# A change to a kernel

A Trainium2 kernel in raw Bass. Each change is traced through the code before it is run; then its result is given, and at the end why.

## The inputs

From the reference program:

~~~python
kernel_name = 'mk_dlrm_tower_d1_rec_r8_d1d704'
~~~

The reference program's inputs, by name, type and shape:

~~~text
dense_ctx: float32 [1024, 16]
ids: int32 [1024, 39]
tbl_0: float32 [1250, 16]
tbl_1: float32 [12500, 16]
tbl_2: float32 [1250, 16]
tbl_3: float32 [12500, 16]
tbl_4: float32 [12500, 16]
tbl_5: float32 [12500, 16]
tbl_6: float32 [125000, 16]
tbl_7: float32 [1000, 16]
tbl_8: float32 [1250, 16]
tbl_9: float32 [12500, 16]
tbl_10: float32 [1000, 16]
tbl_11: float32 [1000, 16]
tbl_12: float32 [125000, 16]
tbl_13: float32 [1250, 16]
tbl_14: float32 [12500, 16]
tbl_15: float32 [125000, 16]
tbl_16: float32 [12500, 16]
tbl_17: float32 [1250, 16]
tbl_18: float32 [12500, 16]
tbl_19: float32 [1000, 16]
tbl_20: float32 [12500, 16]
tbl_21: float32 [1250, 16]
tbl_22: float32 [125000, 16]
tbl_23: float32 [1000, 16]
tbl_24: float32 [1250, 16]
tbl_25: float32 [125000, 16]
tbl_26: float32 [1250, 16]
tbl_27: float32 [12500, 16]
tbl_28: float32 [12500, 16]
tbl_29: float32 [125000, 16]
tbl_30: float32 [12500, 16]
tbl_31: float32 [12500, 16]
tbl_32: float32 [12500, 16]
tbl_33: float32 [1000, 16]
tbl_34: float32 [1250, 16]
tbl_35: float32 [1000, 16]
tbl_36: float32 [1250, 16]
tbl_37: float32 [1250, 16]
tbl_38: float32 [12500, 16]
W_top1: float32 [272, 512]
b_top1: float32 [512]
W_top2: float32 [512, 256]
b_top2: float32 [256]
W_top3: float32 [256, 1]
L0_rec_W1: float32 [128, 39, 39]
L0_rec_b1: float32 [128]
L0_rec_W2: float32 [128, 128, 39]
L0_rec_b2: float32 [128]
~~~

## The kernel

This version passes the check below.

~~~python
from contextlib import ExitStack
import numpy as np
import concourse.bass as bass
from concourse import mybir
from concourse.alu_op_type import AluOpType as ALU
ACT = mybir.ActivationFunctionType
F32 = mybir.dt.float32
F32R = mybir.dt.float32r
I32 = mybir.dt.int32
P = 128
B, M, D = 1024, 39, 16
S = 128
CTX = 16
F1, F2 = 512, 256
BLOCKS = B // P
QUARTERS = 4
DT = D // QUARTERS
N = DT * P
TILES = BLOCKS * QUARTERS
PAIRS = 2 * TILES
SHIFTS = (M + 1) // 2
SC = 3
K1 = SC * M
C1 = -(-SHIFTS // SC)
LAST_ROWS = (SHIFTS - SC * (C1 - 1)) * M
MB = 4
MA = 12
MD = M - MA
D_BANKS = -(-MD // MB)
A_BANKS = -(-MA // MB)
ORDER = "DDADDADDAD"
EARLY = 1
SLOTS = len(ORDER)
TILE_SLOTS = 2 * SLOTS
RING = 3
assert ORDER.count("D") == D_BANKS and ORDER.count("A") == A_BANKS
BK_ACC1, BK_T = 6, 7
STT_PER_PAIR = 2 * MD + 2
ACT_PER_PAIR = 2 * MA
ADDS_PER_PAIR = A_BANKS + 3
LOOKUPS_FIRST = 22
LOOKUPS_PER_PAIR = 5
GROUPS = ((0, 512), (512, 896), (896, 1024))
def fields(kind, j):
    if kind == "D":
        return range(MB * j, min(MB * j + MB, MD))
    return range(MD + MB * j, min(MD + MB * j + MB, M))
def bank_order():
    slots = [[("A", 0, a) for a in range(A_BANKS)] + [("A", 1, a) for a in range(EARLY)]]
    for p in range(PAIRS):
        d = a = 0
        for kind in ORDER:
            if kind == "D":
                slots.append([("D", p, d)])
                d += 1
            else:
                ahead, bank = divmod(EARLY + a, A_BANKS)
                slots.append([("A", p + 1 + ahead, bank)] if p + 1 + ahead < PAIRS else [])
                a += 1
    return slots
BANK_SLOTS = bank_order()
BANKS = [bank for banks in BANK_SLOTS for bank in banks]
NTH = {bank: n for n, bank in enumerate(BANKS)}
def stt_count(p, j):
    return p * STT_PER_PAIR + 2 * sum(len(fields("D", k)) for k in range(j + 1)) + 2 * (j == D_BANKS - 1)
def act_count(p, j):
    return p * ACT_PER_PAIR + 2 * sum(len(fields("A", k)) for k in range(j + 1))
def layer1_step(p, s):
    slot = SLOTS * p + s
    if slot <= C1:
        return 1, slot
    t, k = divmod(slot - 9, TILE_SLOTS)
    t += 2
    return (t, k // 2) if t < TILES and k % 2 == 0 and k // 2 <= C1 and slot >= 9 else None
def turn_step(p, s):
    t = p // 2 + 2
    return t if p % 2 == 0 and s == 4 and t < TILES else None
def block_step(p, s):
    return p // 8 - 1 if p % 8 == 0 and p and s == 6 else None
MLP_AT = {}
for g, tile in ((0, 17), (1, 29)):
    for c, s in enumerate((0, 6, 10, 14)):
        MLP_AT[TILE_SLOTS * tile + s] = (g, 1, c)
    for c, s in enumerate((0, 6)):
        MLP_AT[TILE_SLOTS * (tile + 1) + s] = (g, 2, c)
    MLP_AT[TILE_SLOTS * (tile + 1) + 10] = (g, 3, 0)
def mlp_step(p, s):
    return MLP_AT.get(SLOTS * p + s)
def staging_uses():
    uses = [("turn", 0), ("turn", 1), ("expand", 0, C1 - 1)]
    for p in range(PAIRS):
        for s in range(SLOTS):
            if (step := layer1_step(p, s)) and step[1] < C1:
                uses.append(("expand", *step))
            if (t := turn_step(p, s)) is not None:
                uses.append(("turn", t))
            if (i := block_step(p, s)) is not None:
                uses.append(("sums", i))
            if step := mlp_step(p, s):
                uses.append(("mlp", *step))
    uses.append(("sums", BLOCKS - 1))
    return {use: n for n, use in enumerate(uses)}
STAGED = staging_uses()
STAGING = list(STAGED)
MLP_STEPS = [use[1:] for use in STAGING if use[0] == "mlp"]
def cin_tower(nc, tables, ids, w1a, w1b, fold, w2, b2, sel, ident, wt1, wt1c, bt1, wt2, bt2, wt3, ctx_t, out):
    with ExitStack() as stack:
        def sb(name, shape, dt=F32):
            return stack.enter_context(nc.sbuf_tensor(name, shape, dt))
        def sem(name):
            return stack.enter_context(nc.semaphore(name))
        ps = stack.enter_context(nc.psum_tensor("ps", [P, 8, N], F32))
        ids_sb = sb("ids_sb", [P, BLOCKS, M], I32)
        e = sb("e", [P, BLOCKS, M * D])
        e_hl = sb("e_hl", [P, 2 * M, D])
        x0t = sb("x0t", [2 * M, 2, N], F32R)
        sel_st = sb("sel_st", [2 * M, C1, K1])
        sel_r = sb("sel_r", [2 * M, C1, K1], F32R)
        ident_sb = sb("ident_sb", [P, P])
        w1_sb = sb("w1_sb", [K1, C1, S])
        w1b_sb = sb("w1b_sb", [K1, C1, S])
        fold_sb = sb("fold_sb", [K1, C1, M])
        b2_sb = sb("b2_sb", [P, S])
        w2_st = sb("w2_st", [P, M * S])
        w2h = sb("w2h", [P, M * S], F32R)
        w2l = sb("w2l", [P, M * S], F32R)
        z1 = sb("z1", [P, 2, N])
        z1_last = sb("z1_last", [P, N])
        x1 = sb("x1", [S, 2, N])
        x1h = sb("x1h", [S, 2, N], F32R)
        x1l = sb("x1l", [S, 2, N], F32R)
        fy = sb("fy", [P, 2, 2, MA, S])
        fsum = sb("fsum", [P, 2, 2, S])
        acc = sb("acc", [P, 2, S])
        p2 = sb("p2", [P, 2, S])
        p2s = sb("p2s", [P, S])
        xs = sb("xs", [S, 2 * P])
        xt = sb("xt", [S, P])
        p1 = sb("p1", [S, B])
        p2t = sb("p2t", [S, B])
        bt1_sb = sb("bt1_sb", [P, F1 // P])
        bt2_sb = sb("bt2_sb", [P, F2 // P])
        wt1_sb = sb("wt1_sb", [P, 2, F1])
        wt1c_sb = sb("wt1c_sb", [CTX, F1])
        wt2_sb = sb("wt2_sb", [P, F1 // P, F2])
        wt3_sb = sb("wt3_sb", [P, F2 // P])
        ctx_sb = sb("ctx_sb", [CTX, B])
        hid1 = sb("hid1", [P, F1 // P, N])
        hid2 = sb("hid2", [P, F2 // P, N])
        y_sb = sb("y_sb", [1, B])
        s_ids = sem("s_ids")
        s_ids_all = sem("s_ids_all")
        s_sel = sem("s_sel")
        s_w1 = sem("s_w1")
        s_w2 = sem("s_w2")
        s_const = sem("s_const")
        s_mlpw = sem("s_mlpw")
        s_look = [sem(f"s_look{i}") for i in range(BLOCKS)]
        s_eh = sem("s_eh")
        s_el = sem("s_el")
        s_selr = sem("s_selr")
        s_w2h = sem("s_w2h")
        s_w2l = sem("s_w2l")
        s_w1sum = sem("s_w1sum")
        s_fold = sem("s_fold")
        s_w1ok = sem("s_w1ok")
        s_full = sem("s_full")
        s_x0t = sem("s_x0t")
        s_rep0 = sem("s_rep0")
        s_ones = sem("s_ones")
        s_z1 = sem("s_z1")
        s_mm1 = sem("s_mm1")
        s_x1h = sem("s_x1h")
        s_x1 = sem("s_x1")
        s_x1l = sem("s_x1l")
        s_y = sem("s_y")
        s_stt = sem("s_stt")
        s_fy = sem("s_fy")
        s_fsum = sem("s_fsum")
        s_p1 = sem("s_p1")
        s_p2s = sem("s_p2s")
        s_p2t = sem("s_p2t")
        s_hid = sem("s_hid")
        s_tail_mm = sem("s_tail_mm")
        s_tail = sem("s_tail")
        s_out = sem("s_out")
        constants = ((ident_sb[:], ident), (b2_sb[:], b2))
        mlp_weights = ((wt1_sb[:], wt1), (wt1c_sb[:], wt1c), (wt2_sb[:], wt2), (wt3_sb[:], wt3), (bt1_sb[:], bt1),
                       (bt2_sb[:], bt2), (ctx_sb[:], ctx_t))
        def emb(p, sub, m):
            d = DT * ((p // 2) % QUARTERS) + 2 * (p % 2) + sub
            return e[:, p // 8, m * D + d:m * D + d + 1]
        def y_bank(n, sub, width):
            return ps[:, 2 * (n % RING) + sub, 0:width]
        def drained(n):
            kind, p, j = BANKS[n]
            return (s_stt, stt_count(p, j)) if kind == "D" else (s_fy, act_count(p, j))
        def z1_of(t, v):
            return z1_last if v == C1 - 1 else z1[:, v % 2, :]
        def p1_ops(t):
            return 3 * t - -(-t // QUARTERS)
        with nc.Block() as block:
            @block.sync
            def _(sp):
                sp.dma_start(ids_sb[:, 0, :], ids[0:P, :]).then_inc(s_ids, 16)
                sp.dma_start(sel_st[:], sel).then_inc(s_sel, 16)
                sp.dma_start(ids_sb[:, 1:BLOCKS, :],
                             ids[P:B, :].rearrange("(t p) m -> p t m", p=P)).then_inc(s_ids_all, 16)
                for dst, src in ((w1_sb[:], w1a), (w1b_sb[:], w1b), (fold_sb[:], fold)):
                    sp.dma_start(dst, src).then_inc(s_w1, 16)
                for dst, src in constants:
                    sp.dma_start(dst, src).then_inc(s_const, 16)
                sp.dma_start(w2_st[:], w2).then_inc(s_w2, 16)
                for dst, src in mlp_weights:
                    sp.dma_start(dst, src).then_inc(s_mlpw, 16)
                sp.wait_ge(s_tail, 7)
                sp.dma_start(out, y_sb[:]).then_inc(s_out, 16)
                sp.wait_ge(s_out, 16)
            @block.gpsimd
            def _(pool):
                def look_up(n):
                    i, m = divmod(n, M)
                    nc.gpsimd.indirect_dma_start(
                        e[:, i, m * D:(m + 1) * D], None, tables[m], bass.IndirectOffsetOnAxis(ids_sb[:, i, m:m + 1], 0)
                    ).then_inc(s_look[i], 16)
                def added(p, k, j, out, a, b):
                    pool.wait_ge(s_fy, act_count(p, j))
                    if k:
                        pool.wait_ge(s_fsum, ADDS_PER_PAIR * p + k)
                    nc.gpsimd.tensor_tensor(out, a, b, ALU.add).then_inc(s_fsum, 1)
                def first_fields(p):
                    f = fy[:, p % 2, :, 0, :]
                    added(p, 0, 0, f, f, b2_sb[:].rearrange("p (o s) -> p o s", o=1).to_broadcast([P, 2, S]))
                def more_fields(p, j):
                    f, more = fy[:, p % 2, :, 0:4, :], fy[:, p % 2, :, MB * j:MB * (j + 1), :]
                    added(p, j, j, f, f, more)
                    if j == A_BANKS - 2:
                        added(p, j + 1, j, fy[:, p % 2, :, 0:2, :], fy[:, p % 2, :, 0:2, :], fy[:, p % 2, :, 2:4, :])
                def last_fields(p):
                    h, j = p % 2, A_BANKS - 1
                    last = MB * j
                    added(p, j + 1, j, fy[:, h, :, last:last + 2, :], fy[:, h, :, last:last + 2, :],
                          fy[:, h, :, last + 2:last + 4, :])
                    added(p, j + 2, j, fy[:, h, :, 0:2, :], fy[:, h, :, 0:2, :], fy[:, h, :, last:last + 2, :])
                    if p >= 2:
                        pool.wait_ge(s_stt, stt_count(p - 2, 0))
                    added(p, j + 3, j, fsum[:, h, :, :], fy[:, h, :, 0, :], fy[:, h, :, 1, :])
                def position_sum(t):
                    i, q = divmod(t, QUARTERS)
                    n, mine = p1_ops(t), p1[:, i * P:(i + 1) * P]
                    pool.wait_ge(s_x1, t + 1)
                    if t:
                        pool.wait_ge(s_p1, n)
                    nc.gpsimd.tensor_tensor(xs[:], x1[:, t % 2, 0:2 * P], x1[:, t % 2, 2 * P:4 * P],
                                            ALU.add).then_inc(s_p1, 1)
                    pool.wait_ge(s_p1, n + 1)
                    nc.gpsimd.tensor_tensor(xt[:] if q else mine, xs[:, 0:P], xs[:, P:2 * P], ALU.add).then_inc(s_p1, 1)
                    if q:
                        pool.wait_ge(s_p1, n + 2)
                        nc.gpsimd.tensor_tensor(mine, mine, xt[:], ALU.add).then_inc(s_p1, 1)
                pool.wait_ge(s_ids, 16)
                for n in range(M):
                    look_up(n)
                pool.wait_ge(s_ids_all, 16)
                for n in range(M, M + LOOKUPS_FIRST):
                    look_up(n)
                pool.wait_ge(s_const, 16 * len(constants))
                first_fields(0)
                for j in range(1, A_BANKS - 1):
                    more_fields(0, j)
                last_fields(0)
                position_sum(0)
                first_fields(1)
                n = M + LOOKUPS_FIRST
                for p in range(PAIRS):
                    share = LOOKUPS_PER_PAIR + (p < 6)
                    for j in range(1, A_BANKS):
                        step = share * j // A_BANKS - share * (j - 1) // A_BANKS
                        for k in range(n, min(n + step, BLOCKS * M)):
                            look_up(k)
                        n += step
                        if p + 1 < PAIRS:
                            more_fields(p + 1, j) if j < A_BANKS - 1 else last_fields(p + 1)
                    if p % 2 == 0 and p // 2 + 1 < TILES:
                        position_sum(p // 2 + 1)
                    step = share - share * (A_BANKS - 1) // A_BANKS
                    for k in range(n, min(n + step, BLOCKS * M)):
                        look_up(k)
                    n += step
                    if p + 2 < PAIRS:
                        first_fields(p + 2)
            @block.scalar
            def _(act):
                def scaled_fields(p, j):
                    nth = NTH["A", p, j]
                    if j == 0 and p >= 2:
                        act.wait_ge(s_fsum, ADDS_PER_PAIR * (p - 1))
                    act.wait_ge(s_y, nth + 1)
                    for k, m in enumerate(fields("A", j)):
                        for sub in range(2):
                            nc.scalar.activation(fy[:, p % 2, sub, m - MD, :], ps[:, 2 * (nth % RING) + sub, k * S:(k + 1) * S],
                                                 ACT.Copy, scale=emb(p, sub, m)).then_inc(s_fy, 1)
                def turned(t):
                    act.wait_ge(s_full, STAGED["turn", t] + 1)
                    if t >= 2:
                        act.wait_ge(s_mm1, C1 * (t - 1))
                    nc.scalar.activation(x0t[:, t % 2, :], ps[0:2 * M, BK_T, :], ACT.Copy).then_inc(s_x0t, 1)
                def square(t, v):
                    k = C1 * t + v
                    if t == 0 and v < C1 - 1:
                        act.wait_ge(s_rep0, v + 1)
                        src = ps[0:K1, v, :]
                    else:
                        act.wait_ge(s_full, STAGED["expand", t, v] + 1)
                        src = ps[0:K1, BK_T, :]
                    if k >= 2:
                        act.wait_ge(s_mm1, k - 1)
                    if k == C1 - 1:
                        act.wait_ge(s_ones, 1)
                    rows = SC * M if v < C1 - 1 else LAST_ROWS
                    nc.scalar.activation(z1_of(t, v)[0:rows], src[0:rows], ACT.Square).then_inc(s_z1, 1)
                def first_layer(t):
                    act.wait_ge(s_mm1, C1 * (t + 1))
                    if t >= 2:
                        act.wait_ge(s_y, NTH["D", 2 * (t - 2) + 1, D_BANKS - 1] + 1)
                    nc.scalar.activation(x1h[:, t % 2, :], ps[:, BK_ACC1, :], ACT.Relu).then_inc(s_x1h, 1)
                    if t >= 2:
                        act.wait_ge(s_p1, p1_ops(t - 1))
                    nc.scalar.activation(x1[:, t % 2, :], ps[:, BK_ACC1, :], ACT.Relu, scale=0.5).then_inc(s_x1, 1)
                def high_part(i):
                    act.wait_ge(s_look[i], 16 * M)
                    if i:
                        act.wait_ge(s_full, STAGED["turn", QUARTERS * i - 1] + 1)
                    nc.scalar.activation(e_hl[:, 0:M, :].bitcast(F32R), e[:, i, :].rearrange("p (m d) -> p m d", d=D),
                                         ACT.Copy).then_inc(s_eh, 1)
                def sums_turned(i):
                    act.wait_ge(s_full, STAGED["sums", i] + 1)
                    nc.scalar.activation(p2t[:, i * P:(i + 1) * P], ps[:, BK_T, 0:P], ACT.Copy).then_inc(s_p2t, 1)
                def mlp(g, layer, c):
                    lo, hi = GROUPS[g]
                    n = hi - lo
                    act.wait_ge(s_full, STAGED["mlp", g, layer, c] + 1)
                    if layer == 1:
                        nc.scalar.activation(hid1[:, c, 0:n], ps[:, BK_T, 0:n], ACT.Relu,
                                             bias=bt1_sb[:, c:c + 1]).then_inc(s_hid, 1)
                    elif layer == 2:
                        nc.scalar.activation(hid2[:, c, 0:n], ps[:, BK_T, 0:n], ACT.Relu,
                                             bias=bt2_sb[:, c:c + 1]).then_inc(s_hid, 1)
                    else:
                        nc.scalar.activation(y_sb[:, lo:hi], ps[0:1, BK_T, 0:n], ACT.Copy).then_inc(s_hid, 1)
                act.wait_ge(s_sel, 16)
                nc.scalar.activation(sel_r[:], sel_st[:], ACT.Copy).then_inc(s_selr, 1)
                act.wait_ge(s_fold, 1)
                nc.scalar.activation(w1_sb[0:M, 0, :], ps[0:M, BK_ACC1, 0:S], ACT.Copy).then_inc(s_w1ok, 1)
                act.wait_ge(s_w2, 16)
                nc.scalar.activation(w2h[:], w2_st[:], ACT.Copy, scale=0.5).then_inc(s_w2h, 1)
                high_part(0)
                turned(0)
                turned(1)
                for v in range(C1):
                    square(0, v)
                first_layer(0)
                for _, p, j in BANK_SLOTS[0]:
                    scaled_fields(p, j)
                for p in range(PAIRS):
                    for s in range(SLOTS):
                        if step := layer1_step(p, s):
                            if step[1] < C1:
                                square(*step)
                            else:
                                first_layer(step[0])
                        if (t := turn_step(p, s)) is not None:
                            turned(t)
                        if (i := block_step(p, s)) is not None:
                            sums_turned(i)
                        if step := mlp_step(p, s):
                            mlp(*step)
                        for kind, q, j in BANK_SLOTS[1 + SLOTS * p + s]:
                            if kind == "A":
                                scaled_fields(q, j)
                        if p % 8 == 3 and s == 5 and p // 8 + 1 < BLOCKS:
                            high_part(p // 8 + 1)
                sums_turned(BLOCKS - 1)
                lo, hi = GROUPS[2]
                n = hi - lo
                for c in range(F1 // P):
                    act.wait_ge(s_tail_mm, c + 1)
                    nc.scalar.activation(hid1[:, c, 0:n], ps[:, c, 0:n], ACT.Relu, bias=bt1_sb[:, c:c + 1]).then_inc(s_tail, 1)
                for c in range(F2 // P):
                    act.wait_ge(s_tail_mm, F1 // P + c + 1)
                    nc.scalar.activation(hid2[:, c, 0:n], ps[:, F1 // P + c, 0:n], ACT.Relu,
                                         bias=bt2_sb[:, c:c + 1]).then_inc(s_tail, 1)
                act.wait_ge(s_tail_mm, F1 // P + F2 // P + 1)
                nc.scalar.activation(y_sb[:, lo:hi], ps[0:1, BK_ACC1, 0:n], ACT.Copy).then_inc(s_tail, 1)
            @block.vector
            def _(dve):
                def low_part(i):
                    dve.wait_ge(s_eh, i + 1)
                    nc.vector.tensor_tensor(e_hl[:, M:2 * M, :], e[:, i, :].rearrange("p (m d) -> p m d", d=D),
                                            e_hl[:, 0:M, :], ALU.subtract).then_inc(s_el, 1)
                def first_layer_low(t):
                    dve.wait_ge(s_x1, t + 1)
                    nc.vector.scalar_tensor_tensor(x1l[:, t % 2, :], ps[:, BK_ACC1, :], 0.0, x1h[:, t % 2, :], ALU.max,
                                                   ALU.subtract).then_inc(s_x1l, 1)
                nc.vector.memset(z1_last[:], 1.0).then_inc(s_ones, 1)
                dve.wait_ge(s_w1, 3 * 16)
                nc.vector.tensor_tensor(w1_sb[:], w1_sb[:], w1b_sb[:], ALU.add).then_inc(s_w1sum, 1)
                low_part(0)
                dve.wait_ge(s_w2h, 1)
                nc.vector.scalar_tensor_tensor(w2l[:], w2_st[:], 0.5, w2h[:], ALU.mult, ALU.subtract).then_inc(s_w2l, 1)
                first_layer_low(0)
                for p in range(PAIRS):
                    n = p * STT_PER_PAIR
                    for j in range(D_BANKS):
                        nth = NTH["D", p, j]
                        dve.wait_ge(s_y, nth + 1)
                        for k, m in enumerate(fields("D", j)):
                            for sub in range(2):
                                if m == 0:
                                    dve.wait_ge(s_fsum, ADDS_PER_PAIR * (p + 1))
                                if n >= 2:
                                    dve.wait_ge(s_stt, n - 1)
                                y = ps[:, 2 * (nth % RING) + sub, k * S:(k + 1) * S]
                                nc.vector.scalar_tensor_tensor(
                                    acc[:, sub, :] if m < MD - 1 else y, y, emb(p, sub, m),
                                    acc[:, sub, :] if m else fsum[:, p % 2, sub, :], ALU.mult, ALU.add).then_inc(s_stt, 1)
                                n += 1
                        if p % 2 == 0 and j == (3 if p else 5) and p // 2 + 1 < TILES:
                            first_layer_low(p // 2 + 1)
                        if p % 8 == 3 and j == 5 and p // 8 + 1 < BLOCKS:
                            low_part(p // 8 + 1)
                    for sub in range(2):
                        x2 = ps[:, 2 * (nth % RING) + sub, k * S:(k + 1) * S]
                        dve.wait_ge(s_stt, n - 1)
                        if p % 8 == 0:
                            if p:
                                dve.wait_ge(s_p2s, p // 8)
                            nc.vector.tensor_scalar(p2[:, sub, :], x2, 0.0, None, ALU.max).then_inc(s_stt, 1)
                        else:
                            nc.vector.scalar_tensor_tensor(p2[:, sub, :], x2, 0.0, p2[:, sub, :], ALU.max,
                                                           ALU.add).then_inc(s_stt, 1)
                        n += 1
                    if p % 8 == 7:
                        dve.wait_ge(s_stt, n)
                        if p > 8:
                            dve.wait_ge(s_full, STAGED["sums", p // 8 - 1] + 1)
                        nc.vector.tensor_tensor(p2s[:], p2[:, 0, :], p2[:, 1, :], ALU.add).then_inc(s_p2s, 1)
            @block.tensor
            def _(pe):
                def staging(use):
                    if STAGED[use]:
                        kind, *at = STAGING[STAGED[use] - 1]
                        if kind == "turn":
                            pe.wait_ge(s_x0t, at[0] + 1)
                        elif kind == "expand":
                            pe.wait_ge(s_z1, C1 * at[0] + at[1] + 1)
                        elif kind == "sums":
                            pe.wait_ge(s_p2t, at[0] + 1)
                        else:
                            pe.wait_ge(s_hid, MLP_STEPS.index(tuple(at)) + 1)
                def turn(t):
                    pe.wait_ge(s_el, t // QUARTERS + 1)
                    staging(("turn", t))
                    for d in range(DT):
                        mm = nc.tensor.transpose(ps[0:2 * M, BK_T, d * P:(d + 1) * P],
                                                 e_hl[:, :, DT * (t % QUARTERS) + d], ident_sb[:])
                    mm.then_inc(s_full, 1)
                def expand(t, v):
                    if v == 0:
                        pe.wait_ge(s_x0t, t + 1)
                    if t == 0 and v < C1 - 1:
                        nc.tensor.matmul(ps[0:K1, v, :], sel_r[:, v, :], x0t[:, t % 2, :], start=True,
                                         stop=True).then_inc(s_rep0, 1)
                    else:
                        staging(("expand", t, v))
                        nc.tensor.matmul(ps[0:K1, BK_T, :], sel_r[:, v, :], x0t[:, t % 2, :], start=True,
                                         stop=True).then_inc(s_full, 1)
                def layer1(t, v):
                    k = C1 * t + v
                    if v == 0 and t:
                        pe.wait_ge(s_x1l, t)
                    pe.wait_ge(s_z1, k + 1)
                    rows = K1 if v < C1 - 1 else LAST_ROWS + 1
                    nc.tensor.matmul(ps[:, BK_ACC1, :], w1_sb[0:rows, v, :], z1_of(t, v)[0:rows], start=(v == 0),
                                     stop=(v == C1 - 1)).then_inc(s_mm1, 1)
                def layer1_at(t, v):
                    if v < C1:
                        expand(t, v)
                    if v:
                        layer1(t, v - 1)
                def layer2(nth):
                    kind, p, j = BANKS[nth]
                    t, half, mine = p // 2, p % 2, fields(kind, j)
                    if half == 0 and kind == "A" and j == 0:
                        pe.wait_ge(s_x1l, t + 1)
                    if nth >= RING:
                        pe.wait_ge(*drained(nth - RING))
                    cols = slice(mine.start * S, mine.stop * S)
                    for sub in range(2):
                        at = slice((2 * half + sub) * P, (2 * half + sub + 1) * P)
                        y = y_bank(nth, sub, len(mine) * S)
                        nc.tensor.matmul(y, x1h[:, t % 2, at], w2h[:, cols], start=True, stop=False)
                        nc.tensor.matmul(y, x1h[:, t % 2, at], w2l[:, cols], start=False, stop=False)
                        mm = nc.tensor.matmul(y, x1l[:, t % 2, at], w2h[:, cols], start=False, stop=True)
                    mm.then_inc(s_y, 1)
                def sums(i):
                    pe.wait_ge(s_p2s, i + 1)
                    staging(("sums", i))
                    nc.tensor.transpose(ps[:, BK_T, 0:P], p2s[:], ident_sb[:]).then_inc(s_full, 1)
                def mlp(g, layer, c):
                    lo, hi = GROUPS[g]
                    f, y = slice(c * P, (c + 1) * P), ps[:, BK_T, 0:hi - lo]
                    if layer == 1:
                        if c == 0:
                            pe.wait_ge(s_mlpw, 16 * len(mlp_weights))
                            pe.wait_ge(s_p2t, hi // P)
                            pe.wait_ge(s_p1, p1_ops(QUARTERS * hi // P))
                        terms = [(wt1_sb[:, 0, f], p1[:, lo:hi]), (wt1_sb[:, 1, f], p2t[:, lo:hi]),
                                 (wt1c_sb[:, f], ctx_sb[:, lo:hi])]
                    elif layer == 2:
                        pe.wait_ge(s_hid, 7 * g + 4)
                        terms = [(wt2_sb[:, k, f], hid1[:, k, 0:hi - lo]) for k in range(F1 // P)]
                    else:
                        pe.wait_ge(s_hid, 7 * g + 6)
                        y = ps[0:1, BK_T, 0:hi - lo]
                        terms = [(wt3_sb[:, k:k + 1], hid2[:, k, 0:hi - lo]) for k in range(F2 // P)]
                    staging(("mlp", g, layer, c))
                    for k, (w, x) in enumerate(terms):
                        mm = nc.tensor.matmul(y, w, x, start=(k == 0), stop=(k == len(terms) - 1))
                    mm.then_inc(s_full, 1)
                pe.wait_ge(s_const, 16 * len(constants))
                pe.wait_ge(s_w1sum, 1)
                for v in range(C1):
                    mm = nc.tensor.matmul(ps[0:M, BK_ACC1, 0:S], fold_sb[:, v, :], w1_sb[:, v, :], start=(v == 0),
                                          stop=(v == C1 - 1))
                mm.then_inc(s_fold, 1)
                turn(0)
                turn(1)
                pe.wait_ge(s_selr, 1)
                pe.wait_ge(s_w1ok, 1)
                for v in range(C1 + 1):
                    layer1_at(0, v)
                pe.wait_ge(s_w2l, 1)
                for bank in BANK_SLOTS[0]:
                    layer2(NTH[bank])
                for p in range(PAIRS):
                    for s in range(SLOTS):
                        for bank in BANK_SLOTS[1 + SLOTS * p + s]:
                            layer2(NTH[bank])
                        if step := layer1_step(p, s):
                            layer1_at(*step)
                        if (t := turn_step(p, s)) is not None:
                            turn(t)
                        if (i := block_step(p, s)) is not None:
                            sums(i)
                        if step := mlp_step(p, s):
                            mlp(*step)
                sums(BLOCKS - 1)
                lo, hi = GROUPS[2]
                n = hi - lo
                pe.wait_ge(s_p1, p1_ops(TILES))
                pe.wait_ge(s_mlpw, 16 * len(mlp_weights))
                for c in range(F1 // P):
                    f = slice(c * P, (c + 1) * P)
                    nc.tensor.matmul(ps[:, c, 0:n], wt1_sb[:, 0, f], p1[:, lo:hi], start=True, stop=False)
                    nc.tensor.matmul(ps[:, c, 0:n], wt1c_sb[:, f], ctx_sb[:, lo:hi], start=False, stop=False)
                pe.wait_ge(s_p2t, BLOCKS)
                for c in range(F1 // P):
                    f = slice(c * P, (c + 1) * P)
                    nc.tensor.matmul(ps[:, c, 0:n], wt1_sb[:, 1, f], p2t[:, lo:hi], start=False, stop=True).then_inc(s_tail_mm, 1)
                for c in range(F2 // P):
                    f = slice(c * P, (c + 1) * P)
                    for k in range(F1 // P):
                        pe.wait_ge(s_tail, k + 1)
                        mm = nc.tensor.matmul(ps[:, F1 // P + c, 0:n], wt2_sb[:, k, f], hid1[:, k, 0:n], start=(k == 0),
                                              stop=(k == F1 // P - 1))
                    mm.then_inc(s_tail_mm, 1)
                for k in range(F2 // P):
                    pe.wait_ge(s_tail, F1 // P + k + 1)
                    mm = nc.tensor.matmul(ps[0:1, BK_ACC1, 0:n], wt3_sb[:, k:k + 1], hid2[:, k, 0:n], start=(k == 0),
                                          stop=(k == F2 // P - 1))
                mm.then_inc(s_tail_mm, 1)
def pair_rows():
    k, p = np.meshgrid(np.arange(C1), np.arange(K1), indexing="ij")
    shift, h = SC * k + p // M, p % M
    return h, (h + shift) % M, shift, shift < SHIFTS
def selection():
    sel = np.zeros((2 * M, C1, K1), np.float32)
    h, m, _, there = pair_rows()
    for p in range(K1):
        for k in range(C1):
            if there[k, p]:
                sel[[h[k, p], m[k, p]], k, p] = 1
    sel[M:] = sel[:M]
    return sel
def kernel(**inputs):
    from concourse import bacc
    from concourse.bass_utils import run_bass_kernel_spmd
    x = {k: np.asarray(v) for k, v in inputs.items()}
    w1 = x["L0_rec_W1"]
    h, m, shift, there = pair_rows()
    w1a, w1b = np.zeros((2, K1, C1, S), w1.dtype)
    kk, pp = np.nonzero(there)
    w1a[pp, kk] = w1[:, h[kk, pp], m[kk, pp]].T
    w1b[pp, kk] = w1[:, m[kk, pp], h[kk, pp]].T
    w1a[LAST_ROWS, -1] = w1b[LAST_ROWS, -1] = x["L0_rec_b1"]
    fold = np.zeros((K1, C1, M), np.float32)
    for row in (h, m):
        fold[pp, kk, row[kk, pp]] = np.where(shift[kk, pp] > 0, -1, 1)
    arrays = {
        "ids": x["ids"],
        "w1a": w1a, "w1b": w1b, "fold": fold,
        "w2": x["L0_rec_W2"].transpose(1, 2, 0).reshape(S, M * S),
        "b2": np.broadcast_to(x["L0_rec_b2"], (P, S)),
        "sel": selection(), "ident": np.eye(P, dtype=np.float32),
        "wt1": x["W_top1"][:2 * S].reshape(2, S, F1).transpose(1, 0, 2), "wt1c": x["W_top1"][2 * S:],
        "bt1": x["b_top1"].reshape(F1 // P, P).T,
        "wt2": x["W_top2"].reshape(F1 // P, P, F2).transpose(1, 0, 2),
        "bt2": x["b_top2"].reshape(F2 // P, P).T,
        "wt3": x["W_top3"].reshape(F2 // P, P).T,
        "ctx_t": x["dense_ctx"].T,
    }
    tables = {f"tbl_{f}": x[f"tbl_{f}"] for f in range(M)}
    nc = bacc.Bacc("TRN2", target_bir_lowering=False, num_devices=1)
    data, aps = {}, {}
    for name, a in {**arrays, **tables}.items():
        data[f"in_{name}"] = np.ascontiguousarray(a)
        aps[name] = nc.dram_tensor(f"in_{name}", a.shape, mybir.dt.from_np(a.dtype), kind="ExternalInput").ap()
    out = nc.dram_tensor("out_y", (B, 1), F32, kind="ExternalOutput").ap()
    cin_tower(nc, [aps[f"tbl_{f}"] for f in range(M)], **{k: aps[k] for k in arrays},
              out=out.rearrange("b o -> o b"))
    r = run_bass_kernel_spmd(nc, [data], core_ids=[0])
    return r.results[0]["out_y"]
~~~

## The check

Each version is built for the chip and then run in the instruction-level simulator with its race detector on. The run must end, and the outputs must be finite and agree with the reference within bounds. A version can fail by a data race, a semaphore race, a deadlock, NaN or inf, wrong values, a read of memory that it has not written, or a refusal by the build. The simulator fills memory that was never written with NaN and refuses most reads of bytes that still belong to an earlier tile.

## Change 1, to the kernel above

~~~diff
--- before.py
+++ after.py
@@ -24,12 +24,12 @@
 C1 = -(-SHIFTS // SC)
 LAST_ROWS = (SHIFTS - SC * (C1 - 1)) * M
 MB = 4
-MA = 12
+MA = 16
 MD = M - MA
 D_BANKS = -(-MD // MB)
 A_BANKS = -(-MA // MB)
-ORDER = "DDADDADDAD"
-EARLY = 1
+ORDER = "DADDADDADA"
+EARLY = 2
 SLOTS = len(ORDER)
 TILE_SLOTS = 2 * SLOTS
 RING = 3
~~~

### Trace

1. Hunks, in order.
   - `MA` 12 → 16: `MD` 27 → 23, `D_BANKS` 7 → 6, `A_BANKS` 3 → 4; touches `fy`, the `s_stt`, `s_fy` and `s_fsum` counts, and Pool's add tree.
   - `ORDER` becomes "DADDADDADA", `EARLY` 1 → 2: touches the order of layer-2 banks on PE, ACT and DVE, and the PSUM ring of three two-bank slots. `SLOTS` stays 10, so the layer-1 schedule is unchanged.

2. Counts. "D" stands at s = 0, 2, 3, 5, 6, 8 (six) and "A" at 1, 4, 7, 9 (four), so the assert holds. `STT_PER_PAIR` = 48, `ACT_PER_PAIR` = 32, `ADDS_PER_PAIR` = 7. Adds issued per pair: `first_fields` 1, `more_fields` j=1 one, j=2 two (since `j == A_BANKS - 2`), `last_fields` three: 7. Their k values run 0, 1, 2, 3, 4, 5, 6, each waiting for the one before. The counts agree.

3. Does `fy` fit and stay in bounds? `last` = 12, so the slices 12:14 and 14:16 lie inside MA = 16, and the last A bank covers fields 35..38, all written by ACT. `fy` grows from 24576 to 32768 bytes per partition. The total: ids, e, e_hl, x0t 30304; both sel 6552; ident, both w1, fold, b2 9284; three w2 arrays 59904; z1, z1_last and three x1 arrays 18432; fy 32768; fsum, acc, p2, p2s, xs, xt 6144; p1, p2t 8192; the MLP weights, biases and ctx 14368; hid1, hid2, y 16384. The sum is 202332 bytes. The Trainium skill's SBUF page puts the usable space at about 208 KiB, 212992 bytes. It fits.

4. Is reuse of `fy` and `fsum` still guarded? `scaled_fields(p, 0)` waits for `ADDS_PER_PAIR * (p - 1)`, that is, every add of pair p-2. `last_fields` waits for `stt_count(p - 2, 0)`, which covers the m = 0 reads of the old `fsum`. These close.

5. Bank order by hand. Slot list 0 is A(0,0..3), A(1,0), A(1,1). For p = 0, `divmod(EARLY + a, A_BANKS)` gives a=0: (0,2), a=1: (0,3), a=2: (1,0), a=3: (1,1). So s0 D(0,0), s1 A(1,2), s2 D(0,1), s3 D(0,2), s4 A(1,3), s5 D(0,3), s6 D(0,4), s7 A(2,0), s8 D(0,5), s9 A(2,1). In the earlier order, A(2,0) stood at s8.

6. Is tile 1 ready when A(2,0) is issued at s7? `layer2` has t = 1, half = 0, kind A, j = 0, so it runs `pe.wait_ge(s_x1l, t + 1)`, a wait for 2. `s_x1l` rises only in `first_layer_low`: once for tile 0, the second time for tile 1. That one waits `s_x1` ≥ 2, incremented by ACT's `first_layer(1)`, which begins with `act.wait_ge(s_mm1, C1 * (t + 1))`, 14.
   The 14th `s_mm1` increment is `layer1(1, 6)`, k = 13. `layer1_step(0, 7)` returns (1, 7), and `layer1_at(1, 7)` issues `layer1(1, 6)`. In the PE loop, `for bank in BANK_SLOTS[1 + SLOTS * p + s]: layer2(NTH[bank])` comes before `layer1_at(*step)` in the same slot. PE therefore stops at the wait before issuing the matmul that the wait needs. Only 13 increments can exist. The cycle is closed: PE waits on `s_x1l`, DVE on `s_x1`, ACT on `s_mm1`, which needs PE.

7. Could another instruction release it? PE's queue may pull weight loads ahead, according to the Trainium skill's TensorE page, but matmuls stay in program order, and the wait precedes the matmul in the stream. No other line increments `s_x1l` or `s_mm1`. The suspicion stands.

8. A second cycle at the same place: for p = 0 DVE calls `first_layer_low(1)` after `j == (3 if p else 5)`, j = 5. D(0,5) is now at s8, behind A(2,0). DVE must first pass `dve.wait_ge(s_y, nth + 1)` for that bank, which PE has not issued. Under the old order D(0,5) was at s7, before the wait at s8.

9. Later tiles: for t = 2 the v = 7 step falls at slot 9 + 14 = 23, pair 2 s3, and D3 is at s5, before A(4,0) at s7. The steady state would hold; only tile 1 blocks.

10. Ring: bank nth waits for `drained(nth - RING)`, computed from the new counts, and both engines take their banks in that list's order. No overlap of live banks is found before p = 0, s7.

11. Ranking: both cycles arise on every schedule, at the first pair, with no earlier refusal, race or wrong read found. The forecast is a deadlock with PE held at A(2,0) on `s_x1l` ≥ 2.

Verdict before the run: it deadlocks (chance of passing: 2 in 100).

### Result

The version deadlocked.

~~~text
DeadlockException: Deadlock detected!
simulate(): machine quiescent with 7 timeline(s) still parked — deadlock:
  Core 0: DVE waits for PE, PE waits for DVE.
  Core 0: DVE is stuck at I-6034 (EventSemaphore, just before kernel.py:424): s_y (Sem132) is 13 and must be >= 15. PE I-12893 (Matmult, kernel.py:504) would add 1, but comes 6 instructions after I-12887, where PE is stuck; 626 more instructions would add to it.
  Core 0: PE is stuck at I-12887 (EventSemaphore, just before kernel.py:502): s_x1l (Sem131) is 1 and must be >= 2. DVE I-6047 (TensorScalarPtr, kernel.py:403) would add 1, but comes 7 instructions after I-6034, where DVE is stuck; 30 more instructions would add to it.
  Core 0: PL is stuck at I-316 (EventSemaphore, just before kernel.py:254): s_x1 (Sem130) is 1 and must be >= 2. ACT I-2696 (Activation, kernel.py:329) would add 1, but comes 1 instruction after I-2695, where ACT is stuck; 30 more instructions would add to it.
  Core 0: ACT is stuck at I-2695 (Activation, kernel.py:326): s_mm1 (Sem128) is 13 and must be >= 14. PE I-12895 (Matmult, kernel.py:484) would add 1, but comes 7 instructions after I-12887, where PE is stuck; 210 more instructions would add to it.
  Core 0: SP is stuck at I-69 (DMACopy, kernel.py:217): s_tail (Sem141) is 0 and must be >= 7. ACT I-5924 (Activation, kernel.py:388) would add 1, but comes 2652 instructions after I-2695, where ACT is stuck; 6 more instructions would add to it.
~~~

## Trying a fix

Steps 6 and 8 found both cycles: PE's `s_x1l` 1 of 2, ACT's `s_mm1` 13 of 14, DVE's `s_y` 13 of 15. The repair must put A(2,0) after slot 7 and D(0,5); moving two letters of `ORDER` does both and keeps `EARLY` at 2.

~~~diff
--- before.py
+++ after.py
@@ -29,5 +29,5 @@
 D_BANKS = -(-MD // MB)
 A_BANKS = -(-MA // MB)
-ORDER = "DADDADDADA"
+ORDER = "DADDADDDAA"
 EARLY = 2
 SLOTS = len(ORDER)
~~~

D(0,5) moves to s7 and A(2,0) to s8. At s7, D(0,5) waits only for ACT's A(1,3), so `layer1(1, 6)` follows and releases ACT, then DVE. The letter counts stay six and four; SBUF is unchanged at 202332 bytes. Ring waits reach back to earlier slots, and Pool's add counts and lookups close by hand. What remains is a race or wrong value that the deadlock hid in the four-bank add tree. Chance of passing: 90 in 100.

The patched version passed the check.

The pass bears out the cure, in the simulator only; the patched version was not run on a chip. `EARLY` and the four A banks stay; A(2,0) comes one slot later. "The repair must put A(2,0) after slot 7" is too strong: calling `layer1_at` before `layer2` in a slot, with `j == 4` for pair 0, also breaks both cycles. "Ring waits reach back to earlier slots" fails in slot list 0, where A(0,3) waits for A(0,0).

## Why change 1 failed

The rule comes from the code: each engine runs its stream in order, and a wait whose increment sits behind it in a closed chain never ends. Before the change, A(2,0) stood at s8, behind both the slot 7 call of `layer1_at` and D(0,5). A chip would hang too (not run): the Trainium skill's page on debugging hangs names unsatisfiable semaphore waits as a cause.

The trace in hindsight. The forecast was right, and the deciding steps 6 and 8 hold as to both cycles.

Step 6 is false in one place: "DVE on `s_x1`". In the run DVE never reaches that wait; it stands at `s_y` before D(0,5), as step 8 then describes. The `s_x1` chain still blocks on its own through ACT.

The counts in step 2, the 202332 bytes in step 3 and the bank list in step 5 recount correctly. The patched version keeps the counts, the buffers and the layer-1 schedule, which settles the doubts of steps 2 to 4 for the simulator. It swaps the banks of s7 and s8 in each pair.

To carry over. When a change to an interleaved static schedule moves a consumer earlier, follow the waits that feed it through every engine and check that none of them needs an instruction that stands behind the consumer in its own engine's stream. Include the order within a slot and special cases for the first tile.
